# A change to a kernel

A Trainium2 kernel in raw Bass. Each change is traced through the code before it is run; then its result is given, and at the end why.

## The inputs

The reference program's inputs, by name, type and shape:

~~~text
x: float32 [12500, 48]
src: int32 [212500]
dst: int32 [212500]
edge_attr_48: float32 [212500, 48]
edge_weight: float32 [212500]
L0_gnn_eps: float32 [1]
L2_gnn_w_rel1: float32 [48, 48]
L2_gnn_w_root1: float32 [48, 48]
L2_gnn_b1: float32 [48]
L2_gnn_w_rel2: float32 [48, 48]
L2_gnn_w_root2: float32 [48, 48]
L2_gnn_b2: float32 [48]
L3_gnn_w: float32 [48, 48]
L3_gnn_b: float32 [48]
~~~

## The kernel

This version passes the check below. Parts that the changes do not touch are left out, as marked.

~~~python
import concourse.bass as bass
from concourse import mybir
from contextlib import ExitStack
F32 = mybir.dt.float32
BF16 = mybir.dt.bfloat16
I32 = mybir.dt.int32
U8 = mybir.dt.uint8
ALU = mybir.AluOpType
ACT = mybir.ActivationFunctionType
AX = mybir.AxisListType
N, E, D = 12500, 212500, 48
P = 128
# ... lines 13 to 18 left out
K = 8
T = 128
GB = 5
RING = 2 * GB
UNITS_MOST = (E + (K - 1) * NB * NB) // K
BATCHES = RING * -(-((UNITS_MOST + (T - 1) * NB) // T) // RING)
U = BATCHES * T
ROW = D + 4
META = 3
ZROW = K * D + META
NOBODY = 255
RC = 4
RS = 4
RB = 2 * RS
EC = RC * RB * -(-(EFULL + 1) // (RC * RB))
CC = 16
CI = 8
# ... lines 36 to 41 stand in the diff
DST, SRC = 0, 1
PASSES = [(DST, "edge"), (SRC, "plain"), (SRC, "plain"), (DST, "plain"), (DST, "plain"), (DST, "weight")]
def rounds(engine, n, body):
    body(0)
    with engine.Fori(1, n) as i:
        body(i)
def wait_past(engine, semaphore, count):
    if not isinstance(count, int) or count > 0:
        engine.wait_ge(semaphore, count)
def load_blocks(engine, registers, numbers):
    engine.load(registers, numbers)
    return [engine.snap(r, min_val=0, max_val=NB - 1) for r in registers]
def gnn_program(nc, x_in, src_in, dst_in, ea_in, w_in, eps_in, w_rel1, w_root1, b1, w_rel2, w_root2, b2,
                w3, b3, out):
    assert EC % (2 * CC) == 0 and NB % QB == 0 and BATCHES <= 512 and REST > 0 and 0 < ETAIL <= P
    ds = bass.ds
    with ExitStack() as ctx:
        def sb(name, shape, dt=F32):
            return ctx.enter_context(nc.sbuf_tensor(name, shape, dt))
        def sem(name):
            return ctx.enter_context(nc.semaphore(name))
# ... lines 63 to 68 left out
        unit_dram = nc.dram_tensor("messages_in_parts", (2 * U, K * W3), BF16).ap()
        ones = sb("ones", [128, 128])
        before = sb("before", [128, 128])
# ... lines 72 to 83 left out
        ND = NB * D
        V3_N = NB * W3 // 2
        BIG = sb("BIG", [128, 4 * ND + V3_N])
        X, H, AGG = BIG[:, 0:ND], BIG[:, ND:2 * ND], BIG[:, 2 * ND:3 * ND]
        V3_WORDS = BIG[:, 3 * ND:3 * ND + V3_N]
        V3 = V3_WORDS.bitcast(BF16)
        TMP = BIG[:, 3 * ND + V3_N:4 * ND + V3_N]
# ... lines 91 to 94 left out
        edge = V3_WORDS[:, 0:4 * EC].rearrange("p (c k) -> p c k", k=4)
        field = {"src_part": edge[:, :, 0], "dst_part": edge[:, :, 1], "weight": edge[:, :, 2], "dst_blk": edge[:, :, 3]}
# ... lines 97 to 116 left out
        w_s = sb("w_s", [128, BATCHES, K])
# ... lines 118 to 127 left out
        rows = [TMP[:, s * GB * K * ROW:(s + 1) * GB * K * ROW].rearrange("p (t k c) -> p t k c", k=K, c=ROW)
                for s in range(2)]
        WORK_N = 11400
        WORK = sb("WORK", [128, WORK_N])
# ... lines 132 to 148 left out
        def upper(words):
            return words.bitcast(BF16).rearrange("p (k f h) -> p k f h", f=D, h=2)[:, :, :, 1]
# ... lines 151 to 161 left out
        picked = TMP[:, 0:RC * NBX].rearrange("p (a b) -> p a b", b=NBX)
        junk = TMP[:, RC * NBX:RC * NBX + RC * P]
        zeros = TMP[:, ND - K * W3:ND]
# ... lines 165 to 168 left out
        SEL = [carve(128, [T * K], BF16) for _ in range(GB)]
        part_row = [carve(128, [GB, T * K], U8) for _ in range(2)]
        msg = [carve(128, [K, W3], BF16) for _ in range(RING)]
        pair_sum = [carve(P, [2, D]) for _ in range(GB)]
        used[0] = GB * T * K // 2 + 2 * GB * T * K // 4
        rest_w = [carve(128, [K * D]) for _ in range(GB)]
        z_low = [carve(128, [K, D], BF16) for _ in range(GB)]
        rest = [r.rearrange("p (k f) -> p k f", f=D) for r in rest_w]
        z_middle = [upper(r) for r in rest_w]
        select = [s.rearrange("p (k u) -> p k u", k=K) for s in SEL]
        onehot = [s.rearrange("p (m k) -> p m k", k=K) for s in SEL]
        z_row = [H[:, j * ZROW:(j + 1) * ZROW] for j in range(RING)]
        z = [r[:, 0:K * D].rearrange("p (k f) -> p k f", f=D) for r in z_row]
        z_meta = [r[:, K * D:ZROW].bitcast(U8) for r in z_row]
# ... lines 183 to 188 stand in the diff
        used[0] = 0
        turned_degree = [carve(P, [P]) for _ in range(3)]
        turned_begun = [carve(P, [NB]) for _ in range(3)]
        PSUM = ctx.enter_context(nc.psum_tensor("psum", [128, 8 * 512], F32))
        bank = [PSUM[:, k * 512:(k + 1) * 512] for k in range(8)]
        here_p = bank[7][:, 511:512]
        s_edges, s_x, s_small, s_const = sem("edges_loaded"), sem("x_loaded"), sem("small_loaded"), sem("constants_ready")
        s_fill, s_filled, s_split = sem("fill_ready"), sem("dram_filled"), sem("nodes_split")
        s_zeroed = sem("messages_zeroed")
        s_pool_turn, s_sp_turn = sem("gpsimd_turn"), sem("sync_turn")
        s_dve = sem("vector_step")
        s_coh, s_cmm, s_cnt = sem("count_onehots_ready"), sem("count_onehots_used"), sem("cells_counted")
        s_turn, s_turned, s_blkdram = sem("blocks_turned"), sem("turned_copied"), sem("blocks_written")
# ... lines 202 to 204 left out
        s_blkrow = [sem(f"block_rows_loaded{g}") for g in range(RS)]
        s_roh, s_rf, s_look = sem("rank_onehots_ready"), sem("rank_onehots_widened"), sem("cells_looked_up")
        s_eq, s_rank, s_fin = sem("equal_cells_found"), sem("ranks_summed"), sem("places_moved_on")
        s_meta, s_at = sem("edge_fields_staged"), sem("edge_slots_ready")
        s_scat = [sem(f"edges_scattered{g}") for g in range(RB)]
        s_rows = [sem(f"rows_loaded{s}") for s in range(2)]
        s_took, s_found = sem("slot_fields_taken"), sem("unit_shifts_found")
        s_pturn, s_pcopy, s_pdram = sem("slot_parts_turned"), sem("turned_parts_copied"), sem("slot_parts_written")
        s_target, s_noted, s_mcopied = sem("unit_targets_ready"), sem("unit_fields_added"), sem("unit_fields_taken")
        s_value = sem("node_values_ready")
        s_prow = [sem(f"part_rows_loaded{s}") for s in range(2)]
        s_sel, s_spread = sem("selectors_ready"), sem("messages_selected")
        s_spread3 = [sem(f"slots_selected{b}") for b in range(2)]
# ... lines 218 to 223 stand in the diff
        s_gath = [sem(f"messages_gathered{c}") for c in range(RING)]
        s_oh, s_sum, s_reduced, s_added = (sem("onehots_ready"), sem("batches_summed"), sem("pair_sums_reduced"),
                                           sem("sums_added"))
        s_taken = sem("sums_taken")
        s_var, s_std = sem("variance_ready"), sem("deviation_ready")
        s_whole, s_left, s_cut = sem("values_whole"), sem("values_left"), sem("parts_copied")
        s_centred, s_square = sem("values_centred"), sem("squares_ready")
        s_agg, s_cleared = sem("aggregate_used"), sem("aggregate_cleared")
        s_ones, s_node, s_tr, s_trc = (sem("bias_rows_ready"), sem("aggregate_ready"), sem("blocks_transposed"),
                                       sem("transposes_copied"))
        s_side = sem("blocks_laid_beside")
        s_mm, s_mmu, s_res, s_out = sem("blocks_multiplied"), sem("products_used"), sem("result_ready"), sem("output_written")
        TURNS = EC // (RC * RB)
        COUNTS = EC // (2 * CC)
        PAIRS = BATCHES // RING
# ... lines 239 to 246 left out
        z_first_v = z_dram[0:U, :].rearrange("(p t) c -> p t c", p=128)
        z_zero_v = z_dram[0:U, 0:K * D].rearrange("(i p w) c -> p i w c", p=128, w=RING)
        PARTS = BATCHES * K
        FULLP, RESTP = PARTS // 128, PARTS % 128
        part_rows = [d.rearrange("t (k p) -> (t k) p", k=K) for d in part_dram]
        ea_c = ea_in[0:EFULL * P, :].rearrange("(p c) f -> p c f", p=P)
        HALVES = (slice(0, NB // 2), slice(NB // 2, NB))
        X3, T3 = (a.rearrange("p (b f) -> p b f", f=D) for a in (X, TMP))
        V3b = V3.rearrange("p (b f) -> p b f", f=W3)
        part_of = [V3b[:, :, k * D:(k + 1) * D] for k in range(3)]
        ROOTED = [2 * D, 2 * D, D]
        BIASED = [2 * D, 2 * D, 64]
        def sum_bank(c):
# ... lines 260 to 265 stand in the diff
            return BATCHES * q - plain_before(q)
        block = ctx.enter_context(nc.Block())
        @block.sync
        def _(sp):
            for k, a in ((DST, dst_in), (SRC, src_in)):
                sp.dma_start(node_i[k][:, 0:EFULL], a[0:EFULL * P].rearrange("(p c) -> p c", p=P)).then_inc(s_edges, 16)
            sp.dma_start(w_load[:, 0:EFULL], w_in[0:EFULL * P].rearrange("(p c) -> p c", p=P)).then_inc(s_edges, 16)
            sp.wait_ge(s_fill, 1)
            for a, o in ((dst_in, node_i[DST]), (src_in, node_i[SRC]), (w_in, w_load)):
                sp.dma_start(o[0:ETAIL, EFULL:EFULL + 1], a[EFULL * P:E].rearrange("(p c) -> p c", c=1)).then_inc(s_edges, 16)
            sp.wait_ge(s_const, 1)
            sp.dma_start(z_first_v[:, :, K * D:ZROW], meta_w).then_inc(s_filled, 16)
            for a, b in ((0, 112), (112, FULL)):
# ... lines 279 to 285 left out
            sp.dma_start(eps_sb[:, :], eps_in.rearrange("(a n) -> a n", a=1).to_broadcast([P, 1])).then_inc(s_small, 16)
# ... lines 287 to 292 left out
            def load_columns(i, tail=False):
                for g in range(RB):
# ... lines 295 to 297 left out
                    sp.dma_start(blk_row[g % RS].rearrange("p c k m -> p (c k m)"),
                                 block_dram[ds(n * RC, RC), :, :].rearrange("c k m -> (c k m)")
                                 .unsqueeze(0).to_broadcast([P, RC * 2 * P])).then_inc(s_blkrow[g % RS], 16)
# ... lines 301 to 304 left out
                    else:
                        sp.dma_start(row_buf[g][:, :, 0:D], ea_c[:, ds(n * RC, RC), :]).then_inc(s_load[g], 16)
            rounds(sp, TURNS - 1, load_columns)
            load_columns(TURNS - 1, True)
            sp.wait_ge(s_shiftw, 16)
            sp.dma_start(shift, shift_dram.rearrange("a b -> (a b)").unsqueeze(0).to_broadcast([128, NB * NB])).then_inc(s_shiftb, 16)
            def load_rows(i, s):
                sp.dma_start(rows[s].rearrange("p t k c -> p t (k c)"),
                             rows_v[:, ds(i * RING + s * GB, GB), :]).then_inc(s_rows[s], 16)
# ... lines 314 to 323 left out
            rounds(sp, PAIRS, load_fields)
            for q, (d, kind) in enumerate(PASSES):
                def load_parts(i, s):
                    sp.dma_start(part_row[s].rearrange("p a b -> p (a b)"),
                                 part_dram[1 - d][ds(i * RING + s * GB, GB), :].rearrange("t n -> (t n)")
                                 .unsqueeze(0).to_broadcast([P, GB * T * K])).then_inc(s_prow[s], 16)
                def load_more(i):
                    for s in range(2):
                        sp.wait_ge(s_sel, i * RING + (s + 1) * GB + q * BATCHES)
                        sp.sem_inc(s_sp_turn, 1)
                        load_parts(i + 1, s)
                        if kind == "edge":
                            sp.wait_ge(s_z, i * RING + (s + 1) * GB)
                            sp.sem_inc(s_sp_turn, 1)
                            load_rows(i + 1, s)
                def load_messages(i):
# ... lines 340 to 346 stand in the diff
                            sp.dma_start(z_row[c].bitcast(I32).unsqueeze(1), z_v[:, ds(i * RING + c, 1), :]).then_inc(s_gath[c], 16)
                if q == 0:
                    sp.wait_ge(s_pdram, 32)
                    sp.wait_ge(s_took, 2 * PAIRS)
                    sp.wait_ge(s_value, 1)
                elif q == 1:
                    sp.wait_ge(s_pdram, 64)
                wait_past(sp, s_sel, q * BATCHES)
                for s in range(2):
                    load_parts(0, s)
                    if kind == "edge":
                        load_rows(0, s)
                rounds(sp, PAIRS - 1, load_more)
                for k in range(RING):
                    sp.wait_ge(s_store[k], 16 * PAIRS * (q + 1))
                rounds(sp, PAIRS, load_messages)
# ... lines 363 to 368 left out
        def _(pool):
# ... lines 370 to 407 left out
            rounds(pool, TURNS, scatter_rows)
            pool.iota(u_here, [[T, BATCHES]], base=0, channel_multiplier=1,
                      allow_small_or_imprecise_dtypes=True).then_inc(s_const, 1)
            pool.iota(u_trash, [[T, BATCHES]], base=U, channel_multiplier=1,
                      allow_small_or_imprecise_dtypes=True).then_inc(s_const, 1)
            pool.iota(meta_w[:, :, META - 1], [[T, BATCHES]], base=0, channel_multiplier=1).then_inc(s_const, 1)
            pool.wait_ge(s_const, 19)
            pool.wait_ge(s_took, 2 * PAIRS)
            pool.wait_ge(s_target, 1)
            pool.wait_ge(s_filled, 32)
            for q, (d, kind) in enumerate(PASSES):
                if q == 0:
                    pool.wait_ge(s_zeroed, 32 * FILLS)
                if q == 1:
# ... lines 422 to 442 stand in the diff
                    wait_past(pool, s_added, n)
                    o = AGG[:, ds(b * D, D)]
                    pool.tensor_tensor(o, o, pair_sum[c // 2][:, c % 2, :], ALU.add).then_inc(s_added, 1)
                for t in range(BATCHES + LAG):
                    u = t - LAG
                    if u >= 0 and u % BLOCKS == 0:
                        its_block = load_blocks(pool, sum_regs[0:min(BLOCKS, BATCHES - u)], batch_block[d][0:1, u:min(u + BLOCKS, BATCHES)])
                    if u >= 0:
                        add_sum(u, its_block[u % BLOCKS])
                if q < len(PASSES) - 1:
                    pool.wait_ge(s_agg, q + 1)
                    pool.memset(AGG, 0.0).then_inc(s_cleared, 1)
        @block.scalar
        def _(act):
            act.wait_ge(s_fill, 2)
            act.dma_start(fill_v, filling.rearrange("p k c -> p (k c)").unsqueeze(1)
                          .to_broadcast([128, BATCHES // 2, 2 * K * ROW])).then_inc(s_filled, 16)
            for k in range(2):
                for c in range(EC // P):
                    n = k * (EC // P) + c
                    act.wait_ge(s_turn, n + 1)
                    act.copy(turned[k][:, c, :], bank[2 + n % 2][:, 0:P]).then_inc(s_turned, 1)
# ... lines 465 to 472 left out
            def rank_edges(i):
                for g in range(RB):
# ... lines 475 to 477 left out
                    act.copy(ohT_f[g % RS].rearrange("p (c m) -> p c m", m=P), ohT[g % RS][:, :, DST, :]).then_inc(s_rf, 1)
                    wait_past(act, s_scat[g], i * (16 * RC))
                    act.copy(row_buf[g][:, :, D:ROW], edge[:, ds(n * RC, RC), :]).then_inc(s_meta, 1)
                    if g > 0:
                        sum_ranks(i, g - 1)
                    elif not isinstance(i, int):
                        sum_ranks(i - 1, RB - 1)
            act.wait_ge(s_blkdram, 32)
            def fill_messages(i):
                act.dma_start(zero_v[:, ds(i, 1), :, :].rearrange("p i w c -> p (i w) c"),
                              zeros.bitcast(BF16).unsqueeze(1).to_broadcast([128, RING // 2, 2 * K * W3])).then_inc(s_zeroed, 16)
                act.dma_start(z_zero_v[:, ds(i, 1), :, :].rearrange("p i w c -> p (i w) c"),
                              zeros[:, 0:K * D].bitcast(I32).unsqueeze(1).to_broadcast([128, RING, K * D])).then_inc(s_zeroed, 16)
# ... lines 491 to 493 left out
            rounds(act, FILLS, rank_and_fill)
# ... lines 495 to 497 left out
            def take_fields(i):
                for s in range(2):
                    cols = ds(i * RING + s * GB, GB)
                    act.wait_ge(s_rows[s], i * 16 + 16)
                    act.copy(slot_part[SRC][:, cols, :], rows[s][:, :, :, D])
                    act.copy(meta_b[:, cols, 0:K], rows[s][:, :, :, D + 1])
                    act.copy(w_s[:, cols, :], rows[s][:, :, :, D + 2]).then_inc(s_took, 1)
            def write_parts(o, nth):
                act.wait_ge(s_pturn, nth)
                for b in range(-(-PARTS // 512)):
                    w = min(512, FULLP * 128 - b * 512)
                    act.copy(part_u8[:, b * 512:b * 512 + w], bank[b][:, 0:w]).then_inc(s_pcopy, 1)
                b, at = divmod(FULLP * 128, 512)
                act.copy(part_u8[0:RESTP, FULLP * 128:FULLP * 128 + 128], bank[b][0:RESTP, at:at + 128]).then_inc(s_pcopy, 1)
# ... lines 512 to 515 left out
            def copy_parts(q, words):
                act.wait_ge(s_whole, q + 1)
                for h in HALVES:
                    act.copy(part_of[0][:, h, :], upper(words)[:, h, :]).then_inc(s_cut, 1)
                for n, h in enumerate(HALVES):
                    act.wait_ge(s_left, 2 * q + n + 1)
                    act.copy(part_of[1][:, h, :], upper(TMP)[:, h, :]).then_inc(s_cut, 1)
            act.wait_ge(s_filled, 32)
            rounds(act, PAIRS, take_fields)
# ... lines 525 to 537 left out
            def copy_transposes(t):
                rows_ = ROOTED[t]
                act.wait_ge(s_node, t + 1)
                def lay_beside(r):
                    at = slice(r * QB * D, (r + 1) * QB * D)
                    wait_past(act, s_tr, t * QUADS + r - 1)
                    for k, a in enumerate(((X, H)[t], AGG)):
                        m = act.copy(beside[r % 2][:, :, k * D:(k + 1) * D], a[:, at].rearrange("p (b f) -> p b f", f=D))
# ... lines 546 to 548 left out
                for r in range(QUADS):
# ... lines 550 to 556 left out
                    act.copy(tT[r % 2][0:rows_, 0:4 * P], bank[2 * (r % 2)][0:rows_, 0:4 * P])
                    act.copy(tT[r % 2][0:rows_, 4 * P:QB * P], bank[2 * (r % 2) + 1][0:rows_, 0:(QB - 4) * P]).then_inc(s_trc, 1)
            for q, (d, kind) in enumerate(PASSES):
                def stage_six(i):
                    for c in range(RING):
                        t = i * RING + c
                        wait_past(act, s_store[c], i * 16 + 16 * PAIRS * q)
                        for b in range(3):
                            if b < 2:
                                act.wait_ge(s_spread3[b], t + (1 + plain_before(q)))
                            else:
                                act.wait_ge(s_spread, t + (1 + q * BATCHES))
                            w = min(3, K - 3 * b)
                            act.copy(msg[c][:, 3 * b:3 * b + w, :].rearrange("p k f -> p (k f)"),
                                     spread_bank(c, 3 * b)[:, 0:w * W3]).then_inc(s_staged[b], 1)
                def take_unit(t):
                    c = t % RING
                    act.wait_ge(s_gath[c], 16 * (q * PAIRS + t // RING + 1))
                    act.copy(slot_part[DST][:, t, :], z_meta[c][:, 0:K])
                    act.copy(goal[DST][:, t:t + 1], z_goal[c]).then_inc(s_mcopied, 1)
                    act.activation(z[c], z[c], ACT.Relu).then_inc(s_relu, 1)
                def take_sum(t):
                    n, c = t + q * BATCHES, t % RING
                    act.wait_ge(s_sum, n + 1)
                    wait_past(act, s_added, n + 1 - RING)
                    act.copy(pair_sum[c // 2][:, c % 2, :], bank[c % GB][:, 0:D]).then_inc(s_taken, 1)
                def note_unit(i, c):
                    wait_past(act, s_store[c], i * 16 + 16 * PAIRS * q)
                    act.copy(z_meta[c], meta_b[:, ds(i * RING + c, 1), :].rearrange("p a c -> p (a c)")).then_inc(s_noted, 1)
                def add_degrees(i, c):
                    t = i * RING + c
                    act.wait_ge(s_sel, t + 1)
                    wait_past(act, s_deg, t)
                    act.activation(junk_sel, SEL[c % GB], ACT.Relu, accum_out=degree[:, ds(t, 1)]).then_inc(s_deg, 1)
                def note_units(i):
# ... lines 592 to 607 stand in the diff
                if q == 0:
                    act.wait_ge(s_pdram, 32)
                    write_parts(DST, 2)
                    square()
                    sqrt(stat[:, 2, :], stat[:, 1, :])
                    sqrt(dinv[:, :], dinv[:, :])
                if q == 2:
                    square()
                    sqrt(stat[:, 2, :], stat[:, 1, :])
                if q >= 3:
                    copy_transposes(q - 3)
                if q >= 4:
                    square()
# ... lines 621 to 624 left out
        def _(pe):
# ... lines 626 to 643 left out
            rounds(pe, COUNTS, count_cells)
# ... lines 645 to 678 left out
            rounds(pe, TURNS, rank_edges)
# ... lines 680 to 718 left out
                    w = 128 if a < FULLP else RESTP
                    m = pe.matmul(bank[a // 4][0:w, a % 4 * 128:a % 4 * 128 + 128], flat[:, a * 128:a * 128 + w], ident_b[:, :],
                                  start=True, stop=True)
                m.then_inc(s_pturn, 1)
            pe.wait_ge(s_took, 2 * PAIRS)
            turn_parts(SRC)
            batch_regs = [pe.alloc_register(f"batch_block{k}") for k in range(BLOCKS)]
            for q, (d, kind) in enumerate(PASSES):
                pe.wait_ge(s_value, q + 1)
                if q < 2:
                    pe.wait_ge(s_pcopy, (q + 1) * (-(-PARTS // 512) + 1))
                def select_rows(first_t, n):
                    its_block = load_blocks(pe, batch_regs[0:n], batch_block[1 - d][0:1, ds(first_t, n)])
# ... lines 732 to 739 stand in the diff
                                    wait_past(pe, s_staged[k // 3], t + (plain_before(q) - 1))
                                o = spread_bank(c, k)[:, k % 3 * W3:(k % 3 + 1) * W3]
                                m = pe.matmul(o, select[c % GB][:, k, :], V3[:, ds(b * W3, W3)], start=True, stop=True)
# ... lines 743 to 751 stand in the diff
                def sum_batches(i):
                    for c in range(RING):
# ... lines 754 to 760 stand in the diff
                                for f, a in enumerate((z_high[c], z_middle[c % GB], z_low[c % GB])):
                                    m = pe.matmul(bank[c % GB][:, 0:D], onehot[c % GB][:, :, k], a[:, k, :],
                                                  start=k == 0 and f == 0, stop=k == K - 1 and f == 2)
                        else:
                            if c % 2 == 0:
                                wait_past(pe, s_reduced, i * GB + (c // 2 + plain_before(q) // 2 - (GB - 1)))
                            for k in range(K):
                                m = pe.matmul(sum_bank(c), onehot[c % GB][:, :, k], msg[c][:, k, :], start=k == 0, stop=k == K - 1)
                        m.then_inc(s_sum, 1)
                rounds(pe, PAIRS, sum_batches)
                if q == 0:
                    count_degrees()
                    pe.wait_ge(s_mcopied, BATCHES)
# ... lines 774 to 778 left out
        def _(dve):
# ... lines 780 to 814 left out
            for d in (DST, SRC):
                step(v.tensor_scalar(level, node_i[d], 1.0 / NB, 0.5 / NB - 0.5, ALU.mult, ALU.add))
                step(v.tensor_scalar(level, level, WHOLE, None, ALU.add))
                step(v.tensor_scalar(part[d], level, -WHOLE, None, ALU.add))
                step(v.scalar_tensor_tensor(blk[d][:, :], part[d], -float(NB), node_i[d], ALU.mult, ALU.add))
# ... lines 820 to 822 left out
            def equal(out_, lanes, ids):
                return v.tensor_tensor(out_, lanes, ids.unsqueeze(1).to_broadcast(list(out_.shape)), ALU.is_equal)
            def count_onehots(i):
                for s in range(2):
                    wait_past(dve, s_cmm, i * 2 + (s - 1))
                    cols = ds(i * (2 * CC) + s * CC, CC)
                    for k in range(2):
                        m = v.tensor_tensor(oh_count[s][k], lane_ck.unsqueeze(1).to_broadcast([P, CC // CI, NBX, CI]),
                                            blk[k][:, cols].rearrange("p (h c) -> p h c", c=CI).unsqueeze(2)
                                            .to_broadcast([P, CC // CI, NBX, CI]), ALU.is_equal)
                    m.then_inc(s_coh, 1)
            rounds(dve, COUNTS, count_onehots)
            v.tensor_copy(field["weight"], w_load)
# ... lines 836 to 844 left out
            for o in (DST, SRC):
# ... lines 846 to 848 left out
                step(v.tensor_scalar(units_i[:, :], count[:, :], float(K - 1), None, ALU.add))
                step(v.tensor_scalar(units_i[:, :], units_i[:, :], kbits, None, ALU.arith_shift_right))
                step(v.tensor_copy(units[:, :], units_i[:, :]))
                step(v.tensor_tensor_scan(run[:, :], units[:, :], units[:, :], 0.0, ALU.add, ALU.max))
                step(v.tensor_scalar(tot_i[:, :], run[:, NB - 1:NB], float(T - 1), None, ALU.add))
# ... lines 854 to 857 left out
                step(v.tensor_tensor(run[:, :], run[:, :], units[:, :], ALU.subtract))
                step(v.tensor_scalar(tot[:, :], start[:, :], float(T), None, ALU.mult))
                step(v.tensor_scalar(first[o][:, :], run[:, :], tot[:, 0:1], None, ALU.add))
                step(v.tensor_scalar(begun[:, :], batch_no[:, :], start[:, 0:1], None, ALU.is_ge))
                product()
                step(v.tensor_scalar(batch_block[o][:, :], bank[7][0:1, 0:BATCHES], -1.0, None, ALU.add))
            product()
            step(v.tensor_scalar(place[0:NB, 0:NB], bank[1][0:NB, 0:NB], float(K), None, ALU.mult))
            product()
            step(v.tensor_tensor(run[:, :], bank[1][0:NB, 0:NB], first[SRC][:, :], ALU.subtract))
            v.engine_nop().then_inc(s_shift, 1)
            dve.wait_ge(s_blkdram, 32)
            def rank_onehots(i, g):
# ... lines 871 to 873 left out
                v.tensor_tensor(ohT[g % RS].rearrange("p c k m -> p (c k m)"),
                                blk_row[g % RS][0:NBX, :, :, :].rearrange("p c k m -> p (c k m)"),
                                here_p[0:NBX, :].to_broadcast([NBX, RC * 2 * P]), ALU.is_equal)
                for k in range(2):
                    m = equal(oh[k][g % RS], lane_rk, blk[k][:, ds(n * RC, RC)])
                m.then_inc(s_roh, 1)
            def rank_finish(i, g, mark):
                n = i * RB + g
                dve.wait_ge(s_look, n + 1)
                v.tensor_tensor(place[:, :], place[:, :], bank[0][0:NBX, 0:NBX], ALU.add)
                mark(v.tensor_tensor(picked, bank[1][:, 0:RC * NBX].rearrange("p (a b) -> p a b", b=NBX),
                                     oh[SRC][g % RS].rearrange("p b a -> p a b"), ALU.mult))
                v.sem_inc(s_fin, 1)
                mark(v.tensor_reduce(seen[g], picked, AX.X, ALU.add))
            def rank_slots(i, g):
# ... lines 889 to 891 left out
                v.tensor_tensor(at_stage[g], seen[g], rank[g], ALU.add).then_inc(s_at, 1)
            def rank_edges(i, mark):
                for g in range(RB):
# ... lines 895 to 897 left out
                    elif not isinstance(i, int):
# ... lines 899 to 901 left out
                    elif not isinstance(i, int):
# ... lines 903 to 911 left out
            def find_shifts(i, mark):
                its_block = load_blocks(dve, batch_regs, batch_block[SRC][0:1, ds(i * RING, RING)])
                for s in range(2):
                    cols = ds(i * RING + s * GB, GB)
                    dve.wait_ge(s_rows[s], i * 16 + 16)
                    wait_past(dve, s_found, i * 2 + (s - 1))
                    for j in range(GB):
                        v.scalar_tensor_tensor(hit[s][:, j, :], lane[:, :], rows[s][:, j, 0, D + 3:D + 4],
                                               shift[:, ds(its_block[s * GB + j] * NB, NB)], ALU.is_equal, ALU.mult)
                    mark(v.tensor_copy(u_dblk[:, cols], rows[s][:, :, 0, D + 3]))
                    v.tensor_reduce(u_shift[:, cols], hit[s], AX.X, ALU.add).then_inc(s_found, 1)
            stepped_rounds(PAIRS, 2, find_shifts)
            dve.wait_ge(s_found, 2 * PAIRS)
            dve.wait_ge(s_const, 19)
            step(v.tensor_scalar(u_valid, u_dblk, float(NB), None, ALU.is_lt))
            step(v.tensor_tensor(u_shift, u_shift, u_here, ALU.add))
            step(v.tensor_tensor(u_a, u_shift, u_trash, ALU.subtract))
            step(v.tensor_tensor(u_a, u_a, u_valid, ALU.mult))
            step(v.tensor_tensor(goal[SRC][:, :], u_a, u_trash, ALU.add))
            v.sem_inc(s_target, 1)
            step(v.memset(AGG, 0.0))
            dve.wait_ge(s_took, 2 * PAIRS)
# ... lines 934 to 936 left out
            def per_node(a):
                return a.unsqueeze(2).to_broadcast([P, NB, D])
            A3, H3 = blocks(AGG), blocks(H)
            cuts = [0]
            def cut_values(words):
                v.sem_inc(s_whole, 1)
                cuts[0] += 1
                for h in HALVES:
                    v.tensor_tensor(T3[:, h, :], blocks(words)[:, h, :], upper(words)[:, h, :], ALU.subtract).then_inc(s_left, 1)
                for n, h in enumerate(HALVES):
                    dve.wait_ge(s_left, 2 * cuts[0] - 1 + n)
                    m = v.tensor_tensor(part_of[2][:, h, :], T3[:, h, :], upper(TMP)[:, h, :], ALU.subtract)
# ... lines 949 to 960 left out
            def layernorm():
                step(v.tensor_reduce(stat[:, 0, :], X3, AX.X, ALU.add))
                step(v.tensor_scalar(stat[:, 0, :], stat[:, 0, :], 1.0 / D, None, ALU.mult))
                for h in HALVES:
                    v.tensor_tensor(X3[:, h, :], X3[:, h, :], stat[:, 0, h].unsqueeze(2).to_broadcast([P, NB // 2, D]), ALU.subtract)\
                        .then_inc(s_centred, 1)
                for n, h in enumerate(HALVES):
                    dve.wait_ge(s_square, 2 * norms[0] + n + 1)
                    m = v.tensor_reduce(stat[:, 1, h], T3[:, h, :], AX.X, ALU.add)
                norms[0] += 1
                step(m)
                step(v.tensor_scalar(stat[:, 1, :], stat[:, 1, :], 1.0 / D, EPS, ALU.mult, ALU.add))
                inverse_root(stat[:, 2, :])
                step(v.tensor_tensor(X3, X3, per_node(stat[:, 2, :]), ALU.mult))
# ... lines 975 to 986 left out
            for q, (d, kind) in enumerate(PASSES):
                def selector(i, c):
                    t = i * RING + c
                    if c % GB == 0:
                        dve.wait_ge(s_prow[c // GB], i * 16 + (q * PAIRS + 1) * 16)
                    wait_past(dve, s_spread, t + (q * BATCHES - (GB - 1)))
                    if kind == "edge":
                        wait_past(dve, s_deg, t - (GB - 1))
                    if kind == "plain":
                        m = v.tensor_tensor(SEL[c % GB], part_row[c // GB][:, c % GB, :], here_p.to_broadcast([128, T * K]), ALU.is_equal)
                    else:
                        m = v.tensor_scalar(SEL[c % GB], part_row[c // GB][:, c % GB, :], here[:, 0:1], None, ALU.is_equal)
                    m.then_inc(s_sel, 1)
                def form(i, c):
# ... lines 1001 to 1025 stand in the diff
                wait_past(dve, s_cleared, q)
                def reduce_pair(t):
                    n, c = t + q * BATCHES, t % RING
                    dve.wait_ge(s_sum, n + 2)
                    wait_past(dve, s_added, n + 2 - RING)
# ... lines 1031 to 1048 stand in the diff
                        if kind == "edge":
# ... lines 1050 to 1058 stand in the diff
                    dve.wait_ge(s_small, 16 * 9)
                    step(v.tensor_scalar(eps_sb[:, :], eps_sb[:, :], 1.0, None, ALU.add))
                    step(v.scalar_tensor_tensor(AGG, X, eps_sb[:, 0:1], AGG, ALU.mult, ALU.add))
                    step(v.tensor_tensor(X, X, AGG, ALU.add))
                    v.sem_inc(s_agg, 1)
                    dve.wait_ge(s_dturn, 1)
                    for k, (a, b) in enumerate(CHUNKS):
                        v.tensor_copy(turned_degree[k][0:b - a, :], bank[5][0:b - a, k * P:(k + 1) * P])
                        m = v.tensor_copy(turned_begun[k][0:b - a, :], bank[6][0:b - a, k * NB:(k + 1) * NB])
                    m.then_inc(s_dcopy, 1)
                    layernorm()
                    dve.wait_ge(s_dsum, 1)
                    step(v.tensor_copy(stat[:, 3, :], bank[7][:, 0:NB]))
                    step(v.tensor_copy(dinv[:, :], stat[:, 3, :]))
                    step(v.tensor_tensor(dinv[:, 0:NB - 1], stat[:, 3, 0:NB - 1], stat[:, 3, 1:NB], ALU.subtract))
                    step(v.tensor_scalar(dinv[:, :], dinv[:, :], 1.0, None, ALU.add))
                    inverse_root(dinv[:, :])
                    step(v.tensor_tensor(H3, X3, per_node(dinv[:, :]), ALU.mult))
                elif q in (1, 2):
                    step(v.tensor_tensor(H, H, AGG, ALU.add))
                    v.sem_inc(s_agg, 1)
                    step(v.tensor_tensor(H3, H3, per_node(dinv[:, :]), ALU.mult))
                    if q == 1:
                        step(v.tensor_tensor(H3, H3, per_node(dinv[:, :]), ALU.mult))
                    else:
                        step(v.tensor_tensor(X, X, H, ALU.add))
                        layernorm()
                elif q == 3:
                    transform(0, lambda at, got: v.tensor_scalar(H[:, at], got, 0.0, None, ALU.max))
                    v.sem_inc(s_agg, 1)
                elif q == 4:
                    transform(1, lambda at, got: v.tensor_tensor(X[:, at], X[:, at], got, ALU.add))
                    v.sem_inc(s_agg, 1)
                    layernorm()
                else:
                    transform(2, lambda at, got: v.scalar_tensor_tensor(X[:, at], got, 0.0, X[:, at], ALU.max, ALU.add))
# ... lines 1095 to 1101 left out
def kernel(**inputs):
# ... lines 1103 to 1108 left out
    for name in _INS:
        a = _np.ascontiguousarray(inputs[name])
        arrays[f"in_{name}_dram"] = a
        args.append(nc.dram_tensor(f"in_{name}_dram", a.shape, _mybir.dt.from_np(a.dtype), kind="ExternalInput").ap())
    args.append(nc.dram_tensor("out_0_dram", (N, D), F32, kind="ExternalOutput").ap())
# ... lines 1114 to 1116 left out
~~~

## The check

Each version is built for the chip and then run in the instruction-level simulator with its race detector on. The run must end, and the outputs must be finite and agree with the reference within bounds. A version can fail by a data race, a semaphore race, a deadlock, NaN or inf, wrong values, a read of memory that it has not written, or a refusal by the build. The simulator fills memory that was never written with NaN and refuses most reads of bytes that still belong to an earlier tile.

## Change 1, to the kernel above

~~~diff
--- before.py
+++ after.py
@@ -36,6 +36,7 @@
 QB = 7
 LAG = 4
 BLOCKS = 8
+KA = 4
 EPS = 1e-5
 W3 = 3 * D
 WHOLE = 12582912.0
@@ -183,6 +184,9 @@
         z_goal = [r[:, ZROW - 1:ZROW].bitcast(I32) for r in z_row]
         junk_sel = H[:, RING * ZROW:RING * ZROW + T * K // 2].bitcast(BF16)
         z_high = [upper(r[:, 0:K * D]) for r in z_row]
+        left_w = [TMP[:, k * K * D:(k + 1) * K * D] for k in range(GB)]
+        left = [r.rearrange("p (k f) -> p k f", f=D) for r in left_w]
+        left_high = [upper(r) for r in left_w]
         used[0] = GB * T * K // 2 + 2 * GB * T * K // 4
         tT = [carve(P, [QB * P]) for _ in range(2)]
         beside = [carve(P, [QB, 2 * D]) for _ in range(2)]
@@ -218,6 +222,7 @@
         s_staged = [sem(f"slots_staged{b}") for b in range(3)]
         s_z, s_relu, s_rest, s_low = (sem("messages_formed"), sem("messages_cut_at_zero"), sem("rests_ready"),
                                       sem("low_parts_ready"))
+        s_zside, s_parted = sem("first_slots_formed"), sem("upper_parts_copied")
         s_deg, s_dturn, s_dcopy, s_dsum = (sem("degrees_added"), sem("degrees_turned"), sem("turned_degrees_copied"),
                                            sem("degrees_summed"))
         s_store = [sem(f"messages_stored{c}") for c in range(RING)]
@@ -260,6 +265,8 @@
             return bank[c // 2][:, c % 2 * W3:(c % 2 + 1) * W3]
         def spread_bank(c, k):
             return bank[3 * (c % 2) + k // 3]
+        def half_bank(t, k):
+            return bank[2 * (t % 3) + k // KA]
         def plain_before(q):
             return BATCHES * sum(kind == "plain" for _, kind in PASSES[:q])
         def cut_before(q):
@@ -340,7 +347,7 @@
                     for c in range(RING):
                         wait_past(sp, s_sum, i * RING + (c - RING + 1 + (q * BATCHES if not isinstance(i, int) else 0)))
                         sp.sem_inc(s_sp_turn, 1)
-                        if kind == "plain":
+                        if kind != "edge":
                             sp.dma_start(msg[c].rearrange("p k f -> p (k f)").unsqueeze(1), unit_v[:, ds(i * RING + c, 1), :])\
                                 .then_inc(s_gath[c], 16)
                         else:
@@ -422,21 +429,24 @@
                     pool.wait_ge(s_mcopied, BATCHES)
                 for t in range(BATCHES):
                     c = t % RING
-                    if kind == "plain":
-                        pool.wait_ge(s_staged[2], t + 1 + plain_before(q))
+                    if kind != "edge":
+                        if kind == "plain":
+                            pool.wait_ge(s_staged[2], t + 1 + plain_before(q))
+                        else:
+                            pool.wait_ge(s_low, t + 1 + cut_before(q))
+                            pool.wait_ge(s_parted, t + 1)
                         pool.indirect_dma_start(
                             unit_dram, bass.IndirectOffsetOnAxis(ap=goal[1 - d][:, t:t + 1], axis=0),
                             msg[c].rearrange("p k f -> p (k f)"), None).then_inc(s_store[c], 16)
                     else:
                         pool.wait_ge(s_z, t + 1 + cut_before(q))
-                        if q == 0:
-                            pool.wait_ge(s_noted, t + 1)
+                        pool.wait_ge(s_noted, t + 1)
                         pool.indirect_dma_start(
                             z_dram, bass.IndirectOffsetOnAxis(ap=goal[1 - d][:, t:t + 1], axis=0),
                             z_row[c].bitcast(I32), None).then_inc(s_store[c], 16)
                 def add_sum(t, b):
                     n, c = t + q * BATCHES, t % RING
-                    if kind == "plain":
+                    if kind != "edge":
                         pool.wait_ge(s_reduced, (t + plain_before(q)) // 2 + 1)
                     else:
                         pool.wait_ge(s_taken, t + 1 + cut_before(q))
@@ -592,16 +602,41 @@
                     for c in range(RING):
                         add_degrees(i, c)
                         note_unit(i, c)
+                def form_first(t):
+                    c = t % RING
+                    act.wait_ge(s_spread, t + (1 + q * BATCHES))
+                    wait_past(act, s_rest, t - RING + 1 + cut_before(q))
+                    wait_past(act, s_parted, t - RING + 1)
+                    for k in range(KA):
+                        m = act.mul(z[c][:, k, :], half_bank(t, 0)[:, k * D:(k + 1) * D], w_s[:, t, k:k + 1])
+                    m.then_inc(s_zside, 1)
+                def copy_high(t):
+                    c = t % RING
+                    act.wait_ge(s_zside, t + 1)
+                    act.wait_ge(s_z, t + 1 + cut_before(q))
+                    act.wait_ge(s_store[c], 16 * (t // RING + PAIRS * q))
+                    act.copy(msg[c][:, :, 0:D], z_high[c])
+                def copy_middle(t):
+                    act.wait_ge(s_rest, t + 1 + cut_before(q))
+                    act.copy(msg[t % RING][:, :, D:2 * D], left_high[t % GB]).then_inc(s_parted, 1)
                 wait_past(act, s_sum, q * BATCHES)
                 if kind == "plain":
                     rounds(act, PAIRS, stage_six)
+                elif kind == "weight":
+                    for t in range(BATCHES + 2):
+                        if t < BATCHES:
+                            form_first(t)
+                        if 0 <= t - 1 < BATCHES:
+                            copy_high(t - 1)
+                        if 0 <= t - 2:
+                            copy_middle(t - 2)
                 elif kind == "edge":
                     act.wait_ge(s_const, 19)
                     act.wait_ge(s_took, 2 * PAIRS)
                     rounds(act, PAIRS, note_units)
-                if kind != "plain":
+                if kind == "edge":
                     for t in range(BATCHES + LAG):
-                        if kind == "edge" and t < BATCHES:
+                        if t < BATCHES:
                             take_unit(t)
                         if t >= LAG:
                             take_sum(t - LAG)
@@ -732,8 +767,11 @@
                     for at in range(n):
                         t, c, b = first_t + at, (first_t + at) % RING, its_block[at]
                         pe.wait_ge(s_sel, t + (1 + q * BATCHES))
-                        if kind != "plain":
+                        if kind == "edge":
                             wait_past(pe, s_z, t + (cut_before(q) - (GB - 1)))
+                        if kind == "weight":
+                            wait_past(pe, s_z, t + (cut_before(q) - 2))
+                            wait_past(pe, s_zside, t - 2)
                         for k in range(K):
                             if kind == "plain":
                                 if k % 3 == 0:
@@ -743,9 +781,9 @@
                                 if k % 3 == 2:
                                     m.then_inc(s_spread3[k // 3], 1)
                                 continue
+                            o = bank[c % GB][:, k * D:(k + 1) * D] if kind == "edge" else half_bank(t, k)[:, k % KA * D:(k % KA + 1) * D]
                             for f in range(3):
-                                m = pe.matmul(bank[c % GB][:, k * D:(k + 1) * D], select[c % GB][:, k, :],
-                                              V3[:, ds(b * W3 + f * D, D)], start=f == 0, stop=f == 2)
+                                m = pe.matmul(o, select[c % GB][:, k, :], V3[:, ds(b * W3 + f * D, D)], start=f == 0, stop=f == 2)
                         m.then_inc(s_spread, 1)
                 for first_t in range(0, BATCHES, BLOCKS):
                     select_rows(first_t, min(BLOCKS, BATCHES - first_t))
@@ -754,7 +792,7 @@
                         n = i * RING + (c + q * BATCHES)
                         pe.wait_ge(s_gath[c], i * 16 + (q * PAIRS + 1) * 16)
                         pe.wait_ge(s_oh, n + 1)
-                        if kind != "plain":
+                        if kind == "edge":
                             pe.wait_ge(s_low, i * RING + (c + 1 + cut_before(q)))
                             wait_past(pe, s_taken, i * RING + (c + cut_before(q) - (GB - 1)))
                             for k in range(K):
@@ -1001,25 +1039,44 @@
                     dve.wait_ge(s_spread, i * RING + (c + 1 + q * BATCHES))
                     wait_past(dve, s_store[c], i * 16 + 16 * PAIRS * q)
                     got = bank[c % GB][:, 0:K * D].rearrange("p (k f) -> p k f", f=D)
-                    if kind == "edge":
-                        dve.wait_ge(s_rows[c // GB], i * 16 + (PAIRS + 1) * 16)
-                        m = v.tensor_tensor(z[c], got, rows[c // GB][:, c % GB, :, 0:D], ALU.add)
-                    else:
-                        m = v.tensor_tensor(z[c], got, w_s[:, ds(i * RING + c, 1), :].rearrange("p a k -> p (a k)")
-                                            .unsqueeze(2).to_broadcast([128, K, D]), ALU.mult)
-                    m.then_inc(s_z, 1)
+                    dve.wait_ge(s_rows[c // GB], i * 16 + (PAIRS + 1) * 16)
+                    v.tensor_tensor(z[c], got, rows[c // GB][:, c % GB, :, 0:D], ALU.add).then_inc(s_z, 1)
+                def form_rest(t):
+                    c = t % RING
+                    dve.wait_ge(s_spread, t + (1 + q * BATCHES))
+                    wait_past(dve, s_parted, t - RING + 1)
+                    v.tensor_tensor(z[c][:, KA:K, :], half_bank(t, KA)[:, 0:(K - KA) * D].rearrange("p (k f) -> p k f", f=D),
+                                    w_s[:, t, KA:K].unsqueeze(2).to_broadcast([128, K - KA, D]), ALU.mult).then_inc(s_z, 1)
+                def leave_rest(t):
+                    dve.wait_ge(s_zside, t + 1)
+                    dve.wait_ge(s_z, t + 1 + cut_before(q))
+                    wait_past(dve, s_parted, t - GB + 1)
+                    v.tensor_tensor(left[t % GB], z[t % RING], z_high[t % RING], ALU.subtract).then_inc(s_rest, 1)
+                def leave_low(t):
+                    c = t % RING
+                    dve.wait_ge(s_rest, t + 1 + cut_before(q))
+                    dve.wait_ge(s_store[c], 16 * (t // RING + PAIRS * q))
+                    v.tensor_tensor(msg[c][:, :, 2 * D:W3], left[t % GB], left_high[t % GB], ALU.subtract).then_inc(s_low, 1)
                 def select_messages(i):
                     for c in range(RING):
                         selector(i, c)
-                        for lag, stage in () if kind == "plain" else ((2, form),):
-                            if c >= lag:
-                                stage(i, c - lag)
+                        if kind == "edge":
+                            if c >= 2:
+                                form(i, c - 2)
                             elif not isinstance(i, int):
-                                stage(i - 1, RING + c - lag)
+                                form(i - 1, RING + c - 2)
                 if kind == "plain":
                     step(v.tensor_copy(here_p, here[:, :]))
-                rounds(dve, PAIRS, select_messages)
-                if kind != "plain":
+                if kind == "weight":
+                    for t in range(BATCHES + 4):
+                        if t < BATCHES:
+                            selector(t // RING, t % RING)
+                        for lag, stage in ((2, form_rest), (3, leave_rest), (4, leave_low)):
+                            if 0 <= t - lag < BATCHES:
+                                stage(t - lag)
+                else:
+                    rounds(dve, PAIRS, select_messages)
+                if kind == "edge":
                     form(PAIRS - 1, RING - 2)
                     form(PAIRS - 1, RING - 1)
                 dve.wait_ge(s_spread, (q + 1) * BATCHES)
@@ -1031,18 +1088,15 @@
                     v.tensor_reduce(pair_sum[c // 2], bank[c // 2][:, 0:2 * W3]
                                     .rearrange("p (a c f) -> p a f c", a=2, c=3), AX.X, ALU.add).then_inc(s_reduced, 1)
                 def take_rest(t):
-                    if kind == "edge":
-                        dve.wait_ge(s_relu, t + 1)
-                    else:
-                        dve.wait_ge(s_gath[t % RING], 16 * (q * PAIRS + t // RING + 1))
+                    dve.wait_ge(s_relu, t + 1)
                     wait_past(dve, s_sum, t + (q * BATCHES - (GB - 1)))
                     v.tensor_tensor(rest[t % GB], z[t % RING], z_high[t % RING], ALU.subtract).then_inc(s_rest, 1)
                 def take_low(t):
                     dve.wait_ge(s_rest, t + 1 + cut_before(q))
                     v.tensor_tensor(z_low[t % GB], rest[t % GB], z_middle[t % GB], ALU.subtract).then_inc(s_low, 1)
-                late = 0 if kind == "plain" else 1
+                late = 1 if kind == "edge" else 0
                 for t in range(BATCHES + 3):
-                    if kind != "plain" and t < BATCHES:
+                    if kind == "edge" and t < BATCHES:
                         take_rest(t)
                     if 0 <= t - late < BATCHES:
                         o = t - late
@@ -1050,9 +1104,9 @@
                             dve.wait_ge(s_mcopied, o + 1)
                         wait_past(dve, s_sum, o + (q * BATCHES - (GB - 1)))
                         equal(onehot[o % GB], lane_mk, slot_part[d][:, o, :]).then_inc(s_oh, 1)
-                    if kind != "plain" and t < BATCHES:
+                    if kind == "edge" and t < BATCHES:
                         take_low(t)
-                    if kind == "plain" and t % 2 == 1 and 0 <= t - 3 < BATCHES:
+                    if kind != "edge" and t % 2 == 1 and 0 <= t - 3 < BATCHES:
                         reduce_pair(t - 3)
                 dve.wait_ge(s_added, (q + 1) * BATCHES)
                 if q == 0:
~~~

### Trace

1. Hunks in order.
- `KA = 4`: splits K=8 slots into 4+4.
- `left_w`, `left`, `left_high`: five 384-word views at the start of TMP.
- `s_zside`, `s_parted`: two new semaphores.
- `half_bank(t, k)`: bank `2*(t%3)+k//4`, so banks 0 to 5.
- SP: the weight pass gathers `msg[c]` from `unit_v`.
- Pool: it stores `msg[c]` after `s_low` and `s_parted`, and adds after `s_reduced`.
- ACT: `form_first`, `copy_high`, `copy_middle`. `take_sum` becomes edge only.
- PE: new waits and destination banks for weight. The summing phase takes the plain branch.
- DVE: `form_rest`, `leave_rest`, `leave_low`. `take_rest` and `take_low` become edge only, and `reduce_pair` also serves weight.

2. Counter bases. Weight is q=5, and one edge and four plain passes come before it. `plain_before(5)` is 4·BATCHES. The body of `cut_before` is left out; the old waits on `s_z` imply BATCHES at q=5. `s_z`, `s_rest` and `s_low` each still rise once per batch in weight. `s_zside` and `s_parted` start at 0 and are used in this pass only, so their bare `t + 1` counts agree. BATCHES is a multiple of 10, so pairs come out even.

3. PSUM in selection. Batch 0 uses banks 0 and 1, batch 1 uses 2 and 3, batch 2 uses 4 and 5, and batch 3 returns to 0 and 1. Does PE overwrite unread results? At t=3 it waits `s_z >= BATCHES+1`, meaning `form_rest(0)` is done, and `s_zside >= 1`, meaning `form_first(0)` is done. At t=200 the same waits name batch 197. ACT reads the even bank and DVE the odd one, so these two never meet in a bank. Each group of three matmuls finishes before the next `start` in its bank, so clearing the written-bits harms no open group. Columns reach 192 of 512, and both readers take exactly what was written.

4. Operands. `form_rest` has one PSUM input and a broadcast SBUF input [128,4,48]. `act.mul` takes `w_s[:, t, k:k+1]`, a [128,1] value; the Trainium skill's ScalarE page on activation LUTs allows a per-partition pointer as scale. Whether `mul` passes an AP through is builder behaviour not printed, and stays a small residue. `w_s` was filled in pass 0 by `take_fields`, on ACT, under `s_took`.

5. z reuse. `form_first(10)` overwrites `z[0]`. Its readers were `copy_high(0)` and `leave_rest(0)`. It waits `s_rest >= BATCHES+1` and `s_parted >= 1`, which close both, since `copy_high(0)` precedes `copy_middle(0)` on ACT's strict FIFO. `form_rest(10)` waits `s_parted >= 1`, and `copy_middle(0)` had itself waited for `leave_rest(0)`. Reads of z by ACT and DVE both wait on `s_zside` and `s_z`, each engine's own half included, so no read-after-write relies on queue order.

6. `left` reuse. `leave_rest(5)` rewrites slot 0. `copy_middle(0)` is covered by `s_parted >= 1`. Is DVE's own `leave_low(0)` covered? It is issued in trip 4. `leave_rest(5)`, in trip 8, first waits for `s_z` from `form_rest(5)`, issued in trip 7 on the same FIFO. That later completion comes after the earlier read. For TMP's former contents, the last readers are ACT's part copies and DVE's own subtraction into `part_of[2]`, before PE's `s_value` wait; DVE's write sits behind `s_spread` and `s_zside`, and ACT runs `copy_parts` earlier in its stream. The call line itself is left out. 1920 words fit within NB·D.

7. msg reuse. `copy_high(t)` and `leave_low(t)` wait `s_store[c] >= 16*(t//10 + 5*PAIRS)`. At t=0 that is all former stores; at t=10 it is the store of batch 0; at t=BATCHES-1 it is the store ten back. `copy_middle` follows `copy_high` on ACT. Pool issues the next store of the slot only after `s_low` and `s_parted`, both behind that wait, so one DMA at a time feeds each semaphore. Pass 4's matmuls on msg are done: ACT waits `s_sum >= 5*BATCHES`.

8. Aliases. After the reset of `used[0]`, `rest_w` (1920 words) and `z_low` (960) lie over msg. Weight now uses neither. `tT` and `beside` take 1792 + 1344 = 3136 words, under msg's 5760, so `pair_sum` behind is untouched. ACT and PE use them after `s_node` at the pass's end, and pass 4's uses precede `s_value` of pass 5.

9. Deadlock at trip T=20. ACT `form_first(20)` needs PE batch 20, which needs selector 20, `form_rest(17)` and `form_first(17)`. `copy_high(19)` needs `form_rest(19)`, in DVE trip 21. DVE reaches that through `leave_rest(18)` (needs `form_first(18)` and `copy_middle(13)`), `leave_low(17)` (needs the store of 7) and selector 21 (spread 16). All that these need from ACT is earlier ACT work. `copy_middle(18)` needs `leave_rest(18)`, also in DVE trip 21 and dependent only on formed batches. No cycle appears. Tails: ACT runs to BATCHES+1, reaching `copy_middle(BATCHES-1)`; DVE runs to BATCHES+3, reaching `leave_low(BATCHES-1)`.

10. Store and gather. `goal[1-d]` is `goal[SRC]`, as in plain passes 3 and 4, which also have d=DST. SP waits `s_store[k] >= 16*PAIRS*6` for all ten before any gather, so DRAM and msg are settled. For trips past the first, the `s_sum` wait protects msg.

11. Summing. PE waits `s_gath` and `s_oh`, then for each even c `s_reduced >= i*5 + c//2 + 2*BATCHES - 4`. Pair 5 thus waits for pair 0 of this pass before reusing bank 0. Selection reads of banks 0 to 5 ended before the stores did. DVE's `reduce_pair(0)` runs at t=3, after one-hots 0 to 3; the last at t=BATCHES+1 takes BATCHES-2. Pool waits `(t+4*BATCHES)//2+1`, matching one increment per pair. `take_sum` has gone along with the Pool wait on `s_taken`, so no waiter is stranded.

12. Values. High is the upper half of z, `left` is z minus high, middle is its upper half, and low is the remainder written as bf16. Order high, middle, low at offsets 0, 48, 96 matches the reduction's `c=3` axis. All 8·144 elements of msg are written before the store.

13. Edge pass. `form`, `take_rest`, `take_low`, `take_unit` and `take_sum` keep their lags and waits, and Pool's `s_noted` wait was already for q=0, the only edge pass.

14. Weighing. The riskiest new access is the `left` slot rewritten by `leave_rest`, closed by `wait_past(dve, s_parted, t - GB + 1)` together with its `s_z` wait. Next is PE's return to a bank pair after three batches, closed by the `s_z` and `s_zside` waits. No fault was found; the forecast is that this version passes, with a small residue on the AP scale of `act.mul` and on unprinted lines.

Verdict before the run: it passes the check (chance of passing: 84 in 100).

### Result

The version passed the check. It also gave the right result on a Trainium2 chip.

## Why change 1 passed

A near version failed with a data race:

~~~text
RaceCondition: Single-core race (core 0)
READ(WORK) without proper synchronization with prior op WRITE(WORK) which is Activation instruction #9658, but this READ is only synchronized with Activation instructions through #9657. The current op is SDMA packets on SWDGE queue 0 (qPoolDynamic) engines 0,1,2,3,4,5,6,7,8,9,10,11,12,13,14,15 (#3514 on engine 0).
Prior Instruction I-45377 : ACT TensorCopy wait:S[rests_ready]>=371 out=[dt.bfloat16@WORK_set+10288:[[22800, 128], [144, 8], [1, 48]]] in=[dt.bfloat16@BIG_set+42337:[[51744, 128], [2, 384]]]  update:S[upper_parts_copied]++1
[cut]
~~~

From that version to this one:

~~~diff
--- before.py
+++ after.py
@@ -435,5 +435,5 @@
                         else:
                             pool.wait_ge(s_low, t + 1 + cut_before(q))
-                            pool.wait_ge(s_parted, 2 * t + 2)
+                            pool.wait_ge(s_parted, t + 1)
                         pool.indirect_dma_start(
                             unit_dram, bass.IndirectOffsetOnAxis(ap=goal[1 - d][:, t:t + 1], axis=0),
@@ -607,5 +607,5 @@
                     act.wait_ge(s_spread, t + (1 + q * BATCHES))
                     wait_past(act, s_rest, t - RING + 1 + cut_before(q))
-                    wait_past(act, s_parted, 2 * (t - RING + 1))
+                    wait_past(act, s_parted, t - RING + 1)
                     for k in range(KA):
                         m = act.mul(z[c][:, k, :], half_bank(t, 0)[:, k * D:(k + 1) * D], w_s[:, t, k:k + 1])
@@ -616,5 +616,5 @@
                     act.wait_ge(s_z, t + 1 + cut_before(q))
                     act.wait_ge(s_store[c], 16 * (t // RING + PAIRS * q))
-                    act.copy(msg[c][:, :, 0:D], z_high[c]).then_inc(s_parted, 1)
+                    act.copy(msg[c][:, :, 0:D], z_high[c])
                 def copy_middle(t):
                     act.wait_ge(s_rest, t + 1 + cut_before(q))
@@ -1045,5 +1045,5 @@
                     c = t % RING
                     dve.wait_ge(s_spread, t + (1 + q * BATCHES))
-                    wait_past(dve, s_parted, 2 * (t - RING + 1))
+                    wait_past(dve, s_parted, t - RING + 1)
                     v.tensor_tensor(z[c][:, KA:K, :], half_bank(t, KA)[:, 0:(K - KA) * D].rearrange("p (k f) -> p k f", f=D),
                                     w_s[:, t, KA:K].unsqueeze(2).to_broadcast([128, K - KA, D]), ALU.mult).then_inc(s_z, 1)
@@ -1051,5 +1051,5 @@
                     dve.wait_ge(s_zside, t + 1)
                     dve.wait_ge(s_z, t + 1 + cut_before(q))
-                    wait_past(dve, s_parted, 2 * (t - GB + 1))
+                    wait_past(dve, s_parted, t - GB + 1)
                     v.tensor_tensor(left[t % GB], z[t % RING], z_high[t % RING], ALU.subtract).then_inc(s_rest, 1)
                 def leave_low(t):
~~~

Batch t of the weight pass is stored only when all three parts of `msg[c]` are written, two of them by ACT. ACT issues `copy_high(t)` in trip t+1 and `copy_middle(t)` in trip t+2. Only the latter carries `.then_inc(s_parted, 1)`, so `pool.wait_ge(s_parted, t + 1)` names `copy_middle(t)`. The high part precedes it on the same engine, whose queue the PSUM skill page calls strict FIFO, and `s_low` covers the low part.

In the near version both copies raised `s_parted`. The increments came as high 0, high 1, middle 0, high 2, middle 1, so apart from the last batch middle t was number 2t+3. The wait `2 * t + 2` was met by high t+1, one ACT copy too soon. The message fits: a write to WORK that raises `upper_parts_copied` is #9658, while the SWDGE read is synchronized only through #9657, likely the `copy_high` of the next batch.

The rule, from the code: a count on a semaphore shared by copies of one engine must reach at least the last needed increment in issue order, unless another wait covers that copy. The other doubled waits were not at fault: z needs only `copy_high` of the batch ten back from ACT through `s_parted`, and `leave_rest` is also held by `s_zside`, raised by a later ACT instruction than the middle copy it needs.

The trace in hindsight. The forecast was right. Step 7 comes nearest to deciding it, with "`copy_middle` follows `copy_high` on ACT" and Pool waiting for both semaphores, though it never counts which copy raises `s_parted`; step 14 ranks another access as riskiest. Step 9 is false in "DVE reaches that through `leave_rest(18)`": in trip 21 `form_rest(19)` comes before it, and what precedes is `leave_rest(17)`, needing `copy_middle(12)`, and `leave_low(16)`, needing the store of 6. The absence of a cycle stands. Step 2 is false in "The body of `cut_before` is left out": the kernel prints `return BATCHES * q - plain_before(q)`, which gives BATCHES at q=5, the value the step inferred. Step 4 is false in "filled in pass 0": `rounds(act, PAIRS, take_fields)` stands before ACT's loop over `PASSES`, which is earlier still and does no harm. Step 9 also says that `leave_rest(18)` depends only on formed batches, though it waits for `copy_middle(13)` too, which is earlier ACT work. Step 4 left the AP scale of `act.mul` open; the pass settles that it builds and computes correctly.

To carry over. When one engine writes a buffer in parts at different pipeline lags and one semaphore reports them, list the increments in issue order and check that the consumer's count names the last part. A single increment on the last part, on a strict FIFO engine, makes that count simple.
